# A change to a kernel

A Trainium2 kernel in raw Bass. Each change is traced through the code before it is run; then its result is given, and at the end why.

## The inputs

From the reference program:

~~~python
kernel_name = 'mk_gnn_resnorm_d2_gnn_r8_248d2e'
~~~

The reference program's inputs, by name, type and shape:

~~~text
x: float32 [6250, 256]
src: int32 [200000]
dst: int32 [200000]
edge_type_6: int32 [200000]
edge_type_64: int32 [200000]
L0_gnn_query_emb: float32 [256]
L0_gnn_Wq: float32 [256, 256]
L0_gnn_bq: float32 [256]
L0_gnn_Wk: float32 [256, 256]
L0_gnn_bk: float32 [256]
L0_gnn_Wv: float32 [256, 256]
L0_gnn_bv: float32 [256]
L0_gnn_rel_w: float32 [64, 64]
L0_gnn_Wo: float32 [256, 256]
L0_gnn_bo: float32 [256]
L0_gnn_gamma: float32 [256]
L0_gnn_beta: float32 [256]
L1_gnn_W: float32 [6, 256, 256]
L1_gnn_b: float32 [6, 256]
L1_gnn_in_proj_w: float32 [768, 256]
L1_gnn_in_proj_b: float32 [768]
L1_gnn_attn_out_w: float32 [256, 256]
L1_gnn_attn_out_b: float32 [256]
L1_gnn_proj_w: float32 [256, 256]
L1_gnn_proj_b: float32 [256]
~~~

## The kernel

This version passes the check below. Parts that the changes do not touch are left out, as marked.

~~~python
from contextlib import ExitStack
import concourse.bass as bass
from concourse import mybir
ALU = mybir.AluOpType
# ... lines 5 to 10 stand in the diff
P = 128
N = 6250
E = 200000
D = 256
H = 4
HD = D // H
R6 = 6
# ... lines 18 to 21 left out
BIG = float(2 ** 100)
EPS = 1e-5
NB = -(-N // P)
# ... lines 25 to 33 left out
WN = 21
WR = WN * R6
SBW = 12
# ... lines 37 to 39 left out
IW = 304
C1 = 128
CHUNKS4 = 25
# ... lines 43 to 48 stand in the diff
assert N == NU * UN and K1 >= E // C1 + NW
GB0, GB1 = -(-(NQ + 1) // P), -(-(NW + 1) // P)
class Scope:
# ... lines 52 to 56 left out
    def sb(self, name, shape, dt=F32):
        return self.ctx.enter_context(self.nc.sbuf_tensor(f"{self.tag}_{name}", shape, dt))
    def ps(self, name, shape, dt=F32):
        return self.ctx.enter_context(self.nc.psum_tensor(f"{self.tag}_{name}", shape, dt))
    def sem(self, name):
        if not self.give_back:
            return self.ctx.enter_context(self.nc.semaphore(f"{self.tag}_{name}"))
        self.sems.append(self.nc.alloc_semaphore(f"{self.tag}_{name}"))
        return self.sems[-1]
# ... lines 66 to 70 left out
        self.sem, self.n = sem, 0
# ... lines 72 to 75 left out
def past(i, n):
    return not isinstance(i, int) or i >= n
def prepare_phase(nc, a, t):
# ... lines 79 to 86 stand in the diff
        slot = s.sb("slot", [P, NW], I32)
        ubase = s.sb("ubase", [1, NU, 2], I32)
        seq = s.sb("seq", [P, GB1])
        part = s.sb("part", [P, GB1])
        part_i = s.sb("part_i", [P, GB1], I32)
        unit_i = s.sb("unit_i", [P, GB1], I32)
# ... lines 93 to 102 left out
        pad_i = s.sb("pad_i", [2, EPAD - E], I32)
        heads_i = s.sb("heads_i", [1, HEADS], I32)
# ... lines 105 to 107 left out
        pcol_i = s.sb("pcol_i", [P, 1], I32)
# ... lines 109 to 112 left out
        crow_i = s.sb("crow_i", [P, 2, GB1], I32)
        found_i = s.sb("found_i", [P, GB0 + GB1, 512], I32)
# ... lines 115 to 117 left out
        num_i = s.sb("num_i", [P, GB1 * P], I32)
        shr_i = s.sb("shr_i", [P, GB1 * P], I32)
# ... lines 120 to 125 left out
        step = s.sb("step", [P, G1])
        rng = [s.sb(f"rng{L}", [P, G1]) for L in range(2)]
        e0f = s.sb("e0f", [P, G1])
        e0i = [s.sb(f"e0i{L}", [P, G1], I32) for L in range(2)]
        rngneg = [s.sb(f"rngneg{L}", [P, G1]) for L in range(2)]
        rows_i = s.sb("rows_i", [P, G0, 4, P], I32)
# ... lines 132 to 137 left out
        chunk_f = s.sb("chunk_f", [P, G1])
        chunk_i = s.sb("chunk_i", [P, G1], I32)
        chunk_slot = s.sb("chunk_slot", [P, G1], U16)
# ... lines 141 to 145 left out
        uses = s.sb("uses", [P, G2], U16)
# ... lines 147 to 168 left out
        p_r = [s.ps(f"pr{i}", [P, 512]) for i in range(2)]
# ... lines 170 to 215 left out
        with nc.Block() as block:
            @block.vector
            def _(eng):
                v = nc.vector
                def link(ins):
                    eng.wait_ge(dve.sem, dve.up(ins))
                    return dve.n
# ... lines 223 to 245 left out
                def starts(L):
                    for g in range(GB[L]):
                        at = L * GB0 + g
                        eng.wait_ge(gathered[at], 16)
# ... lines 250 to 258 left out
                def visit_counts():
# ... lines 260 to 262 left out
                    link(v.tensor_scalar(shr_i[:, 0:NW], num_i[:, 0:NW], 7, None, ALU.logical_shift_right))
                    link(v.scalar_tensor_tensor(by_unit(off), by_unit(shr_i), float(C1), firsts(srow),
# ... lines 265 to 268 left out
                    link(v.tensor_tensor(by_unit(num_i), by_unit(junk), firsts(srow), ALU.subtract))
                    link(v.tensor_scalar(num_i[:, 0:NW], num_i[:, 0:NW], 7, None, ALU.logical_shift_right))
                    link(v.scalar_tensor_tensor(tiles[:, 0:NW], num_i[:, 0:NW], 1.0, tbeg[:, 0:NW],
                                                ALU.add, ALU.subtract))
                def chunk_ranges():
                    link(v.tensor_tensor(by_unit(srow), by_unit(sorted_start), firsts(sorted_start), ALU.subtract))
# ... lines 275 to 277 left out
                    link(v.tensor_tensor(ours_beg[:, :], ours_end[:, :], ours[:, :], ALU.subtract))
                def chunk_offsets():
                    link(v.scalar_tensor_tensor(off[:, 0:NW], srow[:, 0:NW], 1.0 / C1, tbeg[:, 0:NW],
                                                ALU.mult, ALU.subtract))
                    link(v.tensor_tensor(by_unit(off), by_unit(off),
                                         ours_beg[:, :].unsqueeze(2).to_broadcast([P, NU, SBW]), ALU.add))
                    link(v.tensor_tensor(doff[:, 0:NW - 1], off[:, 1:NW], off[:, 0:NW - 1], ALU.subtract))
                    link(v.tensor_tensor(srow[:, 0:NW], off[:, 0:NW], tbeg[:, 0:NW], ALU.add))
                def chunk_edges():
                    link(v.scalar_tensor_tensor(ours_edge[:, :], ours_beg[:, :], float(-C1),
                                                by_unit(sorted_start)[:, :, 0], ALU.mult, ALU.add))
                    link(v.tensor_tensor(ours_step[:, 0:NU - 1], ours_edge[:, 1:NU], ours_edge[:, 0:NU - 1],
                                         ALU.subtract))
                    link(v.tensor_scalar(past_f[:, :], step[:, 0:G2], 1.0, None, ALU.add))
                    link(v.memset(tiles[:, NW - 1:NW], float(2 * K1)))
                def places(g):
                    if g < G1:
                        link(v.scalar_tensor_tensor(junk[:, 0:NW - 1], tend[1][:, 0:NW - 1], step[:, g:g + 1],
                                                    doff[:, 0:NW - 1], ALU.is_le, ALU.mult,
                                                    accum_out=chunk_f[:, g:g + 1]))
                    if g < G2:
# ... lines 299 to 301 left out
                def first_of_rows():
                    link(v.scalar_tensor_tensor(edge_f[:, :], step[:, 0:G2], float(C1), edge_f[:, :],
                                                ALU.mult, ALU.add))
                    link(v.tensor_scalar(edge_f[:, :], edge_f[:, :], ours_edge[:, 0:1], float(E), ALU.add, ALU.min))
                    plan["edge"] = link(v.tensor_copy(edge_i[:, :], edge_f[:, :]))
                def last_uses(k):
                    link(v.tensor_scalar(junk[:, 0:NW], srow[:, 0:NW], past_f[:, k:k + 1], 0.0,
                                         ALU.subtract, ALU.min))
                    link(v.scalar_tensor_tensor(junk[:, 0:NW], tiles[:, 0:NW], -1.0, junk[:, 0:NW],
                                                ALU.mult, ALU.max, accum_out=uses_f[:, k:k + 1]))
                def chunk_lists():
# ... lines 313 to 321 stand in the diff
                    product()
                    link(v.tensor_copy(srow[:, 0:P * GB[L]], (p_b, p_rows)[L][:, 0:P * GB[L]]))
                    link(v.tensor_tensor(tiles[:, 0:nr], srow[:, 1:nr + 1], srow[:, 0:nr], ALU.subtract))
                    link(v.tensor_scalar(num_i[:, 0:nr], tiles[:, 0:nr], float(cs - 1), None, ALU.add))
                    link(v.tensor_scalar(shr_i[:, 0:nr], num_i[:, 0:nr], cs.bit_length() - 1, None,
                                         ALU.logical_shift_right))
                    link(v.tensor_scalar(tiles[:, 0:nr], shr_i[:, 0:nr], 1.0, None, ALU.max))
                def sort_units():
# ... lines 330 to 338 left out
                    for k, of in enumerate((off, tiles)):
# ... lines 340 to 343 left out
                    link(v.tensor_scalar(keycol[:, :], t.col[:, 0:1], float(UN), None, ALU.mult))
                    link(v.tensor_scalar(of_unit[:, 2, :], t.iota[0:NU, 0:SBW], float(WN), keycol[0:NU, 0:1],
                                         ALU.mult, ALU.add))
                    for k, to in enumerate((sorted_start, tiles, base)):
# ... lines 348 to 352 left out
                    link(v.memset(base[:, NW:NW + 1], float(-FAR)))
                    first = base[0:1, 0:NW].rearrange("p (u x) -> p u x", x=SBW)[:, :, 0]
                    for e in range(2):
                        link(v.tensor_scalar(ubase[:, :, e], first, float(e * SBW * WN // 2), None, ALU.add))
                def first_edges(L):
# ... lines 358 to 360 left out
                    link(v.tensor_tensor(tbeg[:, 0:nr], tend[L][:, 0:nr], tiles[:, 0:nr], ALU.subtract))
                    link(v.scalar_tensor_tensor(off[:, 0:nr], tbeg[:, 0:nr], float(-cs), begin[:, 0:nr],
                                                ALU.mult, ALU.add))
                    link(v.tensor_tensor(doff[:, 0:nr - 1], off[:, 1:nr], off[:, 0:nr - 1], ALU.subtract))
                    link(v.tensor_scalar(step[:, 0:gk], t.iota[:, 0:gk], float(P), t.col[:, 0:1], ALU.mult, ALU.add))
# ... lines 366 to 421 left out
                def make_rows(L, g):
                    rf = rows_f[g % 2]
                    of = rows_i[:, g % G0, :, :]
                    eng.wait_ge(rows_in[g % G0], 48 if L == 0 else 48 + 32 + (32 if g % G0 < G2 else 0) + 32 * (g // G0))
# ... lines 426 to 441 left out
                def take_rows(L, g):
                    product()
                    for dst, k in ((t.src0, 0),) if L == 0 else ((src1, 0), (row1, 1))[g >= G2:]:
                        link(v.tensor_copy(dst[:, P * g:P * g + P], p_rows[:, P * k:P * k + P]))
                    plan["taken", L, g] = dve.n
# ... lines 447 to 503 left out
            def _(eng):
                eng.iota(pcol_i[:, :], [[0, 1]], base=0, channel_multiplier=1).then_inc(iota_done, 2)
                eng.iota(t.iota_i[:, :], [[1, IW]], base=0, channel_multiplier=0).then_inc(iota_done, 2)
# ... lines 507 to 537 left out
                    eng.wait_ge(dve.sem, plan["read", 0, g])
# ... lines 539 to 545 left out
                    eng.wait_ge(dve.sem, plan["read", 1, g - G0])
# ... lines 547 to 556 left out
                eng.wait_ge(dve.sem, plan["taken", 1, G1 - 1])
# ... lines 558 to 562 left out
            def _(eng):
                STARTS, SPREAD, RANGES, ROWS = (8, 9), 21, (36, 67), (45, 76)
                def of_tables(n):
# ... lines 566 to 573 left out
                    for L in range(2):
                        at = n - RANGES[L]
                        if 0 <= at < len(batches(L)):
                            eng.wait_ge(dve.sem, plan["ranges", L, at])
                            if at:
                                eng.wait_ge(dve.sem, plan["range_taken", L, at - 1])
                            summed(at % 2, batches(L)[at][1])
                        at = n - ROWS[L]
                        if 0 <= at < GK[L]:
                            eng.wait_ge(dve.sem, plan["rows", L, at])
                            if at:
                                eng.wait_ge(dve.sem, plan["taken", L, at - 1])
# ... lines 586 to 588 left out
                def summed(d, many, to=p_b):
# ... lines 590 to 640 left out
            def _(eng):
# ... lines 642 to 661 left out
                def tile(i, par, first, rows):
# ... lines 663 to 677 left out
                    act(kv[par][:, :], p_kv[par][:, :], ACT.Copy).then_inc(kv_done, 1)
# ... lines 679 to 681 left out
                    act(rt[par][:, :, :].rearrange("p w c -> p (w c)"), p_r[par][0:R64, :],
                        ACT.Copy).then_inc(rt_done, 1)
                eng.wait_ge(rel_ps, 1)
                act(rel[:, :], p_r[0][:, 0:R64], ACT.Copy, scale=0.2).then_inc(rel_done, 1)
# ... lines 686 to 689 left out
            def _(eng):
# ... lines 691 to 703 left out
                def load(i, par, first, rows):
                    if not first:
                        eng.wait_ge(x_turned, i - 1)
                    eng.dma_start(x[par][0:rows, :], a["x"][bass.ds(i * P, rows), :]).then_inc(x_in[par], 16)
                    if past(i, 2):
                        store(i - 2, par)
                def store(i, par):
                    eng.wait_ge(kv_done, i + 1)
                    eng.sem_inc(t.sp_on, 1)
                    eng.dma_start(t.kv[bass.ds(i * P, P), :], kv[par][:, :]).then_inc(out_kv[par], 16)
# ... lines 714 to 738 left out
def attend_phase(nc, a, t):
    with ExitStack() as ctx:
        s = Scope(nc, ctx, "at", give_back=True)
        CH = 4
# ... lines 743 to 751 left out
        row = [s.sb(f"row{i}", [P, 2 * CH * C0], BF16) for i in range(4)]
        hot = [s.sb(f"hot{i}", [P, CH * C0]) for i in range(2)]
        col64 = s.sb("col64", [P, 1])
        half = s.sb("half", [P, 1])
# ... lines 756 to 806 left out
        with nc.Block() as block:
# ... lines 808 to 829 left out
            def _(eng):
# ... lines 831 to 843 left out
                def store(w, end, of):
# ... lines 845 to 847 left out
                    eng.dma_start(t.sums0[bass.ds(w * WQ, WQ), :].rearrange("n (h c) -> h n c", h=H),
                                  acc[:, bass.ds(of, 1), :].rearrange("p g c -> p (g c)")).then_inc(stored, 16)
# ... lines 850 to 895 left out
            def _(eng):
# ... lines 897 to 904 left out
                def scores(u, j):
# ... lines 906 to 909 left out
                    for c in range(CH):
                        o = CH * (j % 2) + c
                        at = slice(P * c, P * c + P)
# ... lines 913 to 948 left out
            def _(eng):
                act = nc.scalar.activation
                def load_rows(n, b):
                    if past(n, 4):
                        eng.wait_ge(hot_done, (n - 3) * 2)
                    at = bass.ds(n * 2 * CH * C0, 2 * CH * C0)
                    eng.dma_start(row[b][0:R64, :], t.rows0[1, at].partition_broadcast(R64)).then_inc(row_in[b], 16)
                    eng.dma_start(row[b][R64:P, :], t.rows0[0, at].partition_broadcast(P - R64)).then_inc(row_in[b], 16)
# ... lines 957 to 1013 left out
            def _(eng):
# ... lines 1015 to 1081 left out
                v.tensor_scalar(half[:, :], t.col[:, 0:1], float(R64), float(-R64), ALU.is_ge, ALU.mult).then_inc(setup, 1)
                eng.wait_ge(setup, 1)
                v.tensor_tensor(col64[:, :], half[:, :], t.col[:, 0:1], ALU.add).then_inc(setup, 1)
# ... lines 1085 to 1105 left out
def update_phase(nc, a, t):
    with ExitStack() as ctx:
        s = Scope(nc, ctx, "up")
        R = 3
        MASS, VALUES = 3 * VP - 1, (2 * VP - 1, VP + HD)
        wo, gamma, beta, bo, bv, wr, br = t.wo, t.gamma, t.beta, t.bo, t.bv, t.wr, t.br
# ... lines 1112 to 1129 left out
        y = [s.sb(f"y{i}", [P, D]) for i in range(R)]
        yg = s.sb("yg", [P, D])
        yb = s.sb("yb", [P, D])
# ... lines 1133 to 1139 stand in the diff
        p_x = s.ps("px", [P, 512])
        p_r = [s.ps(f"pr{i}", [P, 512]) for i in range(3)]
        w_in, x_in = t.uw_in, t.ux_in
# ... lines 1143 to 1149 left out
        y_done, x1_done = s.sem("y_done"), s.sem("x1_done")
        x1_out = [s.sem(f"x1_out{i}") for i in range(R)]
        xt_ps = s.sem("xt_ps")
# ... lines 1153 to 1160 stand in the diff
            with eng.Fori(3, NB // R) as k:
                for j in range(R):
                    body(k * R + j, j, k, P)
            body(NB - 1, 0, NB // R, N - (NB - 1) * P)
        assert NB % R == 1
        with nc.Block() as block:
# ... lines 1167 to 1176 stand in the diff
                    eng.dma_start(t.x1[bass.ds(i * P, P), :], x1[b][:, :]).then_inc(x1_out[b], 16)
                def tile(i, b, k, rows):
# ... lines 1179 to 1185 left out
                    if past(i, R):
                        eng.dma_start(x[b][0:rows, :], a["x"][bass.ds(i * P, rows), :]).then_inc(x_in[b], 16)
                    eng.dma_start(sums[b][:, 0:H * VP], t.sums0[bass.ds(i * P, P), :]).then_inc(x_in[b], 16)
                    if past(i, R):
                        eng.dma_start(vown[b][:, :].rearrange("p (b c) -> p b c", c=P),
                                      t.kv[bass.ds(i * P, P), :].rearrange("p (b c) -> p b c", c=P)[:, 0:4:3, :]
# ... lines 1192 to 1198 stand in the diff
                for j in range(NB - STORE, NB):
                    store_rows(j, j % R)
                for b in range(R):
                    eng.wait_ge(x1_out[b], 16 * ((NB + R - 1 - b) // R))
                    eng.wait_ge(tx_out[b], 16 * ((NB + R - 1 - b) // R))
            @block.gpsimd
            def _(eng):
                tt = nc.gpsimd.tensor_tensor
                def affine(i, b):
                    if past(i, 1):
                        eng.wait_ge(outer_step, i * 3 - 1)
                    eng.wait_ge(y_done, i * 2 + 2)
                    tt(yg[:, :], y[b][:, :], gamma[:, :], ALU.mult).then_inc(outer_step, 1)
# ... lines 1212 to 1214 left out
                    tt(yb[:, :], yg[:, :], beta[:, :], ALU.add).then_inc(outer_step, 1)
# ... lines 1216 to 1219 left out
                    tt(z2[b][:, :], yb[:, :], x[b][:, :], ALU.add).then_inc(outer_step, 1)
                def tile(i, b, k, rows):
                    eng.wait_ge(x_in[b], k * 48 + 48)
                    if past(i, R):
                        eng.wait_ge(z_done, i - R + 1)
# ... lines 1225 to 1233 stand in the diff
                    eng.wait_ge(msg_done, i + 1)
                    if past(i, R):
# ... lines 1236 to 1239 left out
                def tile(i, b, k, rows):
# ... lines 1241 to 1246 left out
                    if past(i, TURN):
                        turn_rows(i - TURN, b)
                    if past(i, TIMES):
                        for m in range(2):
                            relate_rows(i - TIMES, (b - TIMES) % R, m)
                    if not (isinstance(i, int) and i == NB - 1):
                        turn_message(i + 1, (b + 1) % R)
                    if past(i, TIMES):
                        relate_rows(i - TIMES, (b - TIMES) % R, 2)
# ... lines 1256 to 1262 left out
                def relate_rows(j, b, m):
                    if m == 0:
                        eng.wait_ge(xt_done, j + 1)
                    if past(j, 1):
                        eng.wait_ge(tx_done, j * 3 - 2 + m)
                    for k in range(2):
                        mm = eng.matmul(p_r[m][:, :], xt[b][:, k, :], wr[:, k, 512 * m:512 * m + 512],
# ... lines 1270 to 1274 left out
                for i in range(NB, NB + TIMES):
                    if i - TURN < NB:
                        turn_rows(i - TURN, (i - TURN) % R)
                    for m in range(3):
                        relate_rows(i - TIMES, (i - TIMES) % R, m)
            @block.scalar
            def _(eng):
# ... lines 1282 to 1285 left out
                def tile(i, b, k, rows):
# ... lines 1287 to 1293 left out
                    for h in range(2):
                        act(msg_t[b][:, h, :], p_t[b][:, P * h:P * h + P], ACT.Identity, bias=bv[:, h:h + 1]
# ... lines 1296 to 1301 stand in the diff
                        eng.wait_ge(tx_ps, (j - R) * 3 + 3)
                    act(xt[b][:, :, :].rearrange("p k n -> p (k n)"), p_x[:, 0:D], ACT.Copy).then_inc(xt_done, 1)
# ... lines 1304 to 1307 left out
                deviation(NB - 1, 0, var0, dev0)
                copy_rows(NB - 3, (NB - 3) % R)
# ... lines 1310 to 1315 stand in the diff
                def values(b):
                    whole = sums[b][:, :]
                    return bass.AP(tensor=whole.tensor, offset=whole.offset + 1,
# ... lines 1319 to 1344 left out
                def sum_rows(i, b):
                    eng.wait_ge(out_ps, i + 1)
                    eng.wait_ge(xb_done, i + 1)
                    if past(i, 1):
                        eng.wait_ge(y_done, i * 2)
# ... lines 1350 to 1361 left out
                def norm(i, m, out, of, dev_done, done):
# ... lines 1363 to 1365 left out
                    v.reciprocal(rdev[:, m:m + 1], dev[:, m:m + 1]).then_inc(done, 1)
                    yield
# ... lines 1368 to 1379 stand in the diff
                    if second:
                        moments(i - 2, 1, z2[b2], outer_step, i * 3 - 3)
                    next(row, None)
                    if first:
                        sum_rows(i - 1, b1)
                    next(row, None)
# ... lines 1386 to 1389 left out
                    next(row, None)
                    if first:
                        variance(i - 1, 0, y_done)
                    next(row, None)
# ... lines 1394 to 1398 left out
                    next(row, None)
                    if past(i - 1, R) and first:
                        eng.wait_ge(outer_step, (i - 1 - R) * 3 + 1)
                    mid = norm(i - 1, 0, y[b1], z, dev0, y_done) if first else iter(())
                    next(mid, None)
                    next(last, None)
# ... lines 1405 to 1411 stand in the diff
                    if rows < P:
                        eng.wait_ge(outer_step, (i - R) * 3 + 3)
# ... lines 1414 to 1418 left out
                each(eng, tile)
                stages(NB, NB % R, NB // R, False, True, True)
# ... lines 1421 to 1427 stand in the diff
        SN = SBW * WN
        SR = SBW * WR
        QP = 4 * WR
        HH = SN // 2
# ... lines 1432 to 1441 stand in the diff
        ends = s.sb("ends", [1, NW], U16)
        slot = s.sb("slot", [1, NW], I32)
# ... lines 1444 to 1451 stand in the diff
        out_b = s.sb("out_b", [P, 2])
        proj_b = s.sb("proj_b", [P, D])
# ... lines 1454 to 1463 left out
        x1 = s.sb("x1", [HH, 2, D])
        xb = s.sb("xb", [HH, 2, D])
# ... lines 1466 to 1473 left out
        shr = s.sb("shr", [P, WR])
        gt = [s.sb(f"gt{i}", [WR, GT]) for i in range(2)]
# ... lines 1476 to 1488 stand in the diff
        p_row = s.ps("prow", [P, 512])
        p_m = s.ps("pm", [P, 512])
# ... lines 1491 to 1494 left out
        x_in = [s.sem(f"x_in{i}") for i in range(XR // 4)]
        landed = s.sem("landed")
        hot = s.sem("hot")
        summed = s.sem("summed")
# ... lines 1499 to 1534 left out
        y_done = s.sem("y_done")
        y_out = s.sem("y_out")
# ... lines 1537 to 1565 left out
        with nc.Block() as block:
            @block.sync
            def _(eng):
# ... lines 1569 to 1583 left out
                eng.dma_start(uses[:, :], t.tables1[9][:, :]).then_inc(tables_in, 16)
                for j, of in enumerate((ends, slot, ubase)):
# ... lines 1586 to 1588 left out
                def store(w, end, of):
# ... lines 1590 to 1592 left out
                    eng.dma_start(t.agg[bass.ds(w * WR, WR), :], acc[:, bass.ds(of, 1), :].rearrange("p g c -> p (g c)")
                                  ).then_inc(stored, 16)
                def stores(n):
                    _, last = nc.values_load_multi_w_load_instructions(
                        ends[0:1, bass.ds(n * 6, 6)], engines=[mybir.EngineType.SP], min_val=1,
                        max_val=K1, skip_runtime_bounds_check_because=why)
                    _, of = nc.values_load_multi_w_load_instructions(
                        slot[0:1, bass.ds(n * 6, 6)], engines=[mybir.EngineType.SP], min_val=0,
                        max_val=AR - 1, skip_runtime_bounds_check_because=why)
# ... lines 1602 to 1608 left out
            def _(eng):
                eng.memset(one[:, :], 1.0).then_inc(made, 1)
                eng.wait_ge(made, 1)
                eng.affine_select(member0[:, :], one[:, :], [[-R6, WN]], ALU.is_ge, 0.0, base=0,
                                  channel_multiplier=1).then_inc(made, 1)
                eng.wait_ge(made, 2)
                eng.affine_select(member[:, :], member0[:, :], [[R6, WN]], ALU.is_ge, 0.0, base=R6 - 1,
# ... lines 1616 to 1618 left out
                def tell_landed(j):
                    eng.wait_ge(x_in[j % (XR // 4)], j // (XR // 4) * 64 + 64)
                    eng.sem_inc(landed, 4)
                for j in range(CHUNKS_OF_ROWS // 4):
                    n = j - XR // 4
                    if n == 0:
                        eng.wait_ge(tables_in, 16 * TABLES)
                    if n >= 0 and n % 2 == 0:
                        last_use = nc.values_load_multi_w_load_instructions(
                            uses[0:1, 4 * n:4 * n + 8], engines=[mybir.EngineType.Pool], min_val=1, max_val=K1,
                            skip_runtime_bounds_check_because=why)[1]
                    of = t.src_head if j < XR // 4 else src
                    for g in range(4 * j, 4 * j + 4):
                        if n >= 0:
# ... lines 1633 to 1639 stand in the diff
                        tell_landed(j - 1)
                tell_landed(CHUNKS_OF_ROWS // 4 - 1)
            @block.tensor
            def _(eng):
# ... lines 1644 to 1659 left out
                at = {}
                def places(k, todo):
                    if todo:
                        regs = nc.values_load_multi_w_load_instructions(
                            place[0:1, bass.ds(todo[0][0], len(todo))], engines=[mybir.EngineType.PE], min_val=0,
                            max_val=XR - 1, skip_runtime_bounds_check_because=why)[1]
                        for (c, q), reg in zip(todo, regs):
                            at[q] = reg
                def sums(k, c, q):
                    if q % 5 == 0:
                        eng.wait_ge(hot, k * (CHUNKS // 5) + q // 5 + 1)
# ... lines 1671 to 1679 stand in the diff
                    if c == 0:
                        eng.wait_ge(xt_done, i * 6 + 2 * piece + 2)
# ... lines 1682 to 1687 left out
                def scores(v, i, x):
# ... lines 1689 to 1695 left out
                    at = slice(WR * x, WR * x + WR)
                    for b in range(2):
                        for e in range(2):
                            rows = slice(HD * e, HD * e + HD)
                            mm = eng.matmul(p_sc[e][0:WR, WR * b:WR * b + WR], qk[rows, b, at],
                                            qk[rows, 2 + b, at], start=False, stop=(b == 1))
# ... lines 1702 to 1810 left out
            def _(eng):
# ... lines 1812 to 1827 left out
                def copy_rows(i, piece, k):
# ... lines 1829 to 1831 left out
                    act(xt[piece][:, k, :], p_row[:, 0:QP], ACT.Copy).then_inc(xt_done, 1)
                def copy_shares(v):
# ... lines 1834 to 1836 left out
                    act(shr[:, :], p_m[:, 0:WR], ACT.Copy).then_inc(shr_done, 1)
                def copy_gt(v, x):
# ... lines 1839 to 1841 left out
                    act(gt[x % 2][:, :].rearrange("p (h n) -> p h n", h=H),
                        p_m[0:WR, 0:P].rearrange("p (h n) -> p h n", h=H)[:, :, 0:WN], ACT.Copy).then_inc(gt_done, 1)
                def copy_u(v, i, x):
# ... lines 1845 to 1847 left out
                    act(ut[:, :, :, WN * x:WN * x + WN],
                        p_m[:, 0:2 * GT].rearrange("p (k h n) -> p k h n", k=2, h=H),
                        ACT.Copy).then_inc(u_done, 1)
                def deviations(i):
                    eng.wait_ge(aggr, i * 2 + 2)
                    act(dev[:, :], mv[:, :, 1], ACT.Sqrt, bias=eps[0:HH, 0:1]).then_inc(dev_done, 1)
# ... lines 1854 to 1875 left out
                def store(i):
                    first = first_nodes(i)
                    eng.wait_ge(y_done, i + 1)
                    for half in range(2):
                        rows = (HH, UN - HH)[half]
                        eng.dma_start(out[bass.ds(first[half], rows), :], y[0:rows, half, :]).then_inc(y_out, 16)
                def take_keeps(k, lo, hi):
# ... lines 1883 to 1897 left out
                    for n in range(lo, hi):
                        o = 5 * n % AR
                        act(kp[:, o:o + 5], keep[:, bass.ds(k * CHUNKS + n * 5, 5)], ACT.Copy).then_inc(kept, 1)
# ... lines 1901 to 1948 left out
                eng.wait_ge(y_out, 32 * NU)
            @block.vector
            def _(eng):
                v_ = nc.vector
                def set_head(n):
                    at = slice(25 * n, 25 * n + 25)
                    v_.tensor_copy(rw[:, at], t.row_head[:, at]).then_inc(rw_set, 1)
# ... lines 1956 to 1967 left out
                def add_sum(k, c, q):
                    eng.wait_ge(summed, c + 1)
# ... lines 1970 to 1973 left out
                    v_.scalar_tensor_tensor(acc[:, q % AR, :], acc[:, (q - 1) % AR, :], kp[0:WR, q % AR:q % AR + 1],
                                            p_a[q % BANKS][0:WR, 0:D], ALU.mult, ALU.add).then_inc(acc_done, 1)
# ... lines 1976 to 2007 left out
                def add_bias(i):
# ... lines 2009 to 2011 left out
                    v_.tensor_tensor(xb[:, :, :], x1[:, :, :], proj_b[0:HH, :].unsqueeze(1).to_broadcast([HH, 2, D]),
                                     ALU.add).then_inc(xb_done, 1)
                def take(i, k):
                    eng.wait_ge(g_ps, i * 3 + k + 1)
                    if k < 2:
                        for j in range(2):
                            of, bias = ((att, qkv_b[:, 4 + j:5 + j]), (hid, out_b[:, j:j + 1]))[k]
                            ins = v_.tensor_scalar(of[:, j, :], p_n[:, SN * j:SN * j + SN], bias, None, ALU.add)
# ... lines 2020 to 2026 stand in the diff
                def moments(i):
                    eng.wait_ge(g_done, i * 3 + 3)
                    if past(i, 1):
                        eng.wait_ge(aggr, i * 2)
                    for half in range(2):
                        v_.bn_stats(stats[:, half, :], z[:, half, :]).then_inc(stat, 1)
                    for half in range(2):
                        eng.wait_ge(stat, i * 2 + 1 + half)
                        if half == 0 and past(i, 1):
                            eng.wait_ge(y_done, i)
                        eng.sem_inc(t.dve_on, 1)
                        v_.bn_aggr(mv[:, half, :], stats[:, half, :]).then_inc(aggr, 1)
                def norm(i):
# ... lines 2040 to 2047 stand in the diff
                    ins.then_inc(y_done, 1)
                def turn(k, r, i, x):
# ... lines 2050 to 2070 left out
                v_.memset(acc[:, AR - 1, :], 0.0).then_inc(acc_zero, 1)
# ... lines 2072 to 2077 left out
                v_.tensor_scalar(member6[:, :], member[:, :], 1.0 / R6, None, ALU.mult)
# ... lines 2079 to 2098 left out
def resnorm_gnn(nc, a, out):
    with ExitStack() as ctx:
        s = Scope(nc, ctx, "g")
        t = Tensors()
        t.pads = {n: nc.dram_tensor(f"pad_{n}", [EPAD], I32, kind="Internal").ap()
                  for n in ("src", "dst", "edge_type_6", "edge_type_64")}
        t.kv = nc.dram_tensor("kv_rows", [NB * P, KV], F32, kind="Internal").ap()
        t.rows0 = nc.dram_tensor("rows0", [2, G0 * P * C0], BF16, kind="Internal").ap()
        t.sums0 = nc.dram_tensor("sums0", [NQ * WQ, H * VP], F32, kind="Internal").ap()
# ... lines 2108 to 2130 stand in the diff
            t.rneed0 = s0.sb("rneed0", [1, G0 * P], U16)
            t.rslot0 = s0.sb("rslot0", [1, G0 * P], I32)
            t.ends0 = s0.sb("ends0", [1, NQ], U16)
            t.slot0 = s0.sb("slot0", [1, NQ], I32)
            prepare_phase(nc, a, t)
            t.wo = s0.sb("wo", [P, 2, D])
            t.gamma, t.beta, t.bo = (s0.sb(n, [P, D]) for n in ("gamma", "beta", "bo"))
            t.bv = s0.sb("bv", [P, 2])
            t.wr = s0.sb("wr", [P, 2, R6 * D])
            t.br = s0.sb("br", [P, R6 * D])
            t.ux = [s0.sb(f"ux{i}", [P, D]) for i in range(3)]
            t.uvown = [s0.sb(f"uvown{i}", [P, D]) for i in range(3)]
# ... lines 2143 to 2151 left out
def kernel(**inputs):
# ... lines 2153 to 2158 left out
    for name in _INS:
        arr = _np.ascontiguousarray(inputs[name])
        arrays[f"in_{name}_dram"] = arr
        aps[name] = nc.dram_tensor(f"in_{name}_dram", arr.shape, _mybir.dt.from_np(arr.dtype),
                                   kind="ExternalInput").ap()
    out = nc.dram_tensor("out_0_dram", (N, D), _mybir.dt.float32, kind="ExternalOutput").ap()
# ... lines 2165 to 2167 left out
~~~

## The check

Each version is built for the chip and then run in the instruction-level simulator with its race detector on. The run must end, and the outputs must be finite and agree with the reference within bounds. A version can fail by a data race, a semaphore race, a deadlock, NaN or inf, wrong values, a read of memory that it has not written, or a refusal by the build. The simulator fills memory that was never written with NaN and refuses most reads of bytes that still belong to an earlier tile.

## Change 1, to the kernel above

~~~diff
--- before.py
+++ after.py
@@ -5,6 +5,7 @@
 ACT = mybir.ActivationFunctionType
 AXX = mybir.AxisListType.X
 F32 = mybir.dt.float32
+F32R = mybir.dt.float32r
 BF16 = mybir.dt.bfloat16
 I32 = mybir.dt.int32
 U16 = mybir.dt.uint16
@@ -43,6 +44,7 @@
 CHUNKS = SBW * CHUNKS4 // 4
 K1 = NU * CHUNKS
 RING1 = 25
+ROWS_RING = 24
 ACCS = 8
 CHUNKS_OF_ROWS = -(-(E // C1 + NU + 1) // 32) * 32
 G0, G1, G2 = -(-K0 // P), -(-(K1 + 24) // P), -(-CHUNKS_OF_ROWS // P)
@@ -79,8 +81,8 @@
     with ExitStack() as ctx:
         s = Scope(nc, ctx, "pre", give_back=True)
         src1 = s.sb("src1", [P, G2 * P], I32)
-        row1 = s.sb("row1", [P, G1 * P])
-        keep = s.sb("keep", [P, G1 * P])
+        row1 = s.sb("row1", [P, G1 * P], BF16)
+        keep = s.sb("keep", [P, G1 * P], BF16)
         need = s.sb("need", [P, G1 * P], U16)
         ends = s.sb("ends", [P, NW], U16)
         before = s.sb("before", [P, NW], I32)
@@ -313,9 +315,10 @@
                     link(v.tensor_scalar(uses[:, :], uses_f[:, :], -1.0, float(K1), ALU.mult, ALU.min))
                     link(v.tensor_tensor(chunk_f[:, :], chunk_f[:, :], step[:, 0:G1], ALU.add))
                     link(v.tensor_scalar(chunk_f[:, :], chunk_f[:, :], float(CHUNKS_OF_ROWS - 1), None, ALU.min))
-                    link(v.tensor_copy(chunk_i[:, :], chunk_f[:, :]))
-                    link(v.tensor_scalar(chunk_i[:, :], chunk_i[:, :], 31, None, ALU.bitwise_and))
-                    link(v.tensor_copy(chunk_slot[:, :], chunk_i[:, :]))
+                    link(v.tensor_scalar(chunk_i[:, :], chunk_f[:, :], 2731.0, None, ALU.mult))
+                    link(v.tensor_scalar(chunk_i[:, :], chunk_i[:, :], 16, None, ALU.logical_shift_right))
+                    link(v.scalar_tensor_tensor(chunk_slot[:, :], chunk_i[:, :], float(-ROWS_RING), chunk_f[:, :],
+                                                ALU.mult, ALU.add))
                     plan["chunk_lists"] = link(v.tensor_scalar(chunk_landed[:, :], chunk_f[:, :], 1.0, None, ALU.add))
                 def tile_counts(L):
                     nr, cs = NR[L], CS[L]
@@ -1133,7 +1136,8 @@
         z2 = [s.sb(f"z2{i}", [P, D]) for i in range(R)]
         x1 = [s.sb(f"x1{i}", [P, D]) for i in range(R)]
         xt = [s.sb(f"xt{i}", [P, 2, P]) for i in range(R)]
-        tx = [s.sb(f"tx{i}", [P, R6 * D]) for i in range(R)]
+        tx = [s.sb(f"tx{i}", [P, R6, D]) for i in range(R)]
+        halves = [s.sb(f"halves{i}", [P, R6, 2, D]) for i in range(R)]
         p_to = [s.ps(f"pto{i}", [P, 512]) for i in range(R)]
         p_t = [p[:, 0:D] for p in p_to]
         p_o = [p[:, D:2 * D] for p in p_to]
@@ -1153,8 +1157,10 @@
         xt_done = s.sem("xt_done")
         tx_ps = s.sem("tx_ps")
         tx_done = s.sem("tx_done")
+        high_done = s.sem("high_done")
+        low_done = s.sem("low_done")
         tx_out = [s.sem(f"tx_out{i}") for i in range(R)]
-        TURN, TIMES, TAKE, STORE = 3, 4, 5, 6
+        TURN, TIMES, TAKE, SPLIT, STORE = 3, 4, 5, 6, 7
         def each(eng, body):
             for j in range(3 * R):
                 body(j, j % R, j // R, P)
@@ -1167,10 +1173,10 @@
             @block.sync
             def _(eng):
                 def store_rows(j, b):
-                    eng.wait_ge(tx_done, j * 3 + 3)
+                    eng.wait_ge(low_done, j * 3 + 3)
                     eng.sem_inc(t.sp_on, 1)
                     eng.dma_start(t.tx[bass.ds(j * (P * R6), P * R6), :].rearrange("(p r) o -> p (r o)", r=R6),
-                                  tx[b][:, :]).then_inc(tx_out[b], 16)
+                                  halves[b][:, :, :, :].rearrange("p r k o -> p (r k o)")).then_inc(tx_out[b], 16)
                 def store(i, b):
                     eng.wait_ge(x1_done, i * 2 + 2)
                     eng.sem_inc(t.sp_on, 1)
@@ -1192,7 +1198,7 @@
                                       ).then_inc(x_in[b], 16)
                         store(i - R, b)
                     if past(i, STORE):
-                        store_rows(i - STORE, b)
+                        store_rows(i - STORE, (b - STORE) % R)
                 each(eng, tile)
                 for i in range(NB - R, NB):
                     store(i, i % R)
@@ -1225,9 +1231,18 @@
                     tt(xb[b][:, :], x[b][:, :], bo[:, :], ALU.add).then_inc(xb_done, 1)
                     if past(i, 1):
                         affine(i - 1, (b - 1) % R)
+                    if past(i, SPLIT):
+                        low_halves(i - SPLIT, (b - SPLIT) % R)
+                def low_halves(j, b):
+                    for m in range(3):
+                        eng.wait_ge(high_done, j * 3 + m + 1)
+                        tt(halves[b][:, 2 * m:2 * m + 2, 1, :], tx[b][:, 2 * m:2 * m + 2, :],
+                           halves[b][:, 2 * m:2 * m + 2, 0, :], ALU.subtract).then_inc(low_done, 1)
                 eng.wait_ge(w_in, 16 * 8)
                 each(eng, tile)
                 affine(NB - 1, (NB - 1) % R)
+                for j in range(NB - SPLIT, NB):
+                    low_halves(j, j % R)
             @block.tensor
             def _(eng):
                 def turn_message(i, b):
@@ -1296,6 +1311,15 @@
                             ).then_inc(msg_t_done, 1)
                     if past(i, TURN):
                         copy_rows(i - TURN, b)
+                    if past(i, SPLIT):
+                        high_halves(i - SPLIT, (b - SPLIT) % R, k + (b - SPLIT) // R)
+                def high_halves(j, b, uses):
+                    for m in range(3):
+                        eng.wait_ge(tx_done, j * 3 + m + 1)
+                        if m == 0 and past(j, R):
+                            eng.wait_ge(tx_out[b], uses * 16)
+                        act(halves[b][:, 2 * m:2 * m + 2, 0, :].bitcast(F32R), tx[b][:, 2 * m:2 * m + 2, :],
+                            ACT.Copy).then_inc(high_done, 1)
                 def copy_rows(j, b):
                     eng.wait_ge(xt_ps, j + 1)
                     if past(j, R):
@@ -1310,6 +1334,8 @@
                 deviation(NB - 1, 1, var1, dev1)
                 copy_rows(NB - 2, (NB - 2) % R)
                 copy_rows(NB - 1, (NB - 1) % R)
+                for j in range(NB - SPLIT, NB):
+                    high_halves(j, j % R, j // R)
             @block.vector
             def _(eng):
                 v = nc.vector
@@ -1368,12 +1394,12 @@
                     eng.wait_ge(done, i * 2 + 1)
                     v.tensor_scalar(out[:, :], of[:, :], mv[:, m, 0:1], rdev[:, m:m + 1], ALU.subtract,
                                     ALU.mult).then_inc(done, 1)
-                def take_rows(j, b, uses, m):
+                def take_rows(j, b, m):
                     eng.wait_ge(tx_ps, j * 3 + m + 1)
-                    if m == 0 and past(j, R):
-                        eng.wait_ge(tx_out[b], uses * 16)
-                    v.tensor_tensor(tx[b][:, 512 * m:512 * m + 512], p_r[m][:, :], br[:, 512 * m:512 * m + 512],
-                                    ALU.add).then_inc(tx_done, 1)
+                    if past(j, R):
+                        eng.wait_ge(low_done, (j - R) * 3 + m + 1)
+                    v.tensor_tensor(tx[b][:, 2 * m:2 * m + 2, :].rearrange("p r o -> p (r o)"), p_r[m][:, :],
+                                    br[:, 512 * m:512 * m + 512], ALU.add).then_inc(tx_done, 1)
                 def stages(i, b, k, mean, first, second):
                     b1, b2 = (b - 1) % R, (b - 2) % R
                     row = mean_row(i, b, k) if mean else iter(())
@@ -1405,7 +1431,7 @@
                     next(mid, None)
                     if past(i, TAKE):
                         for m in range(3):
-                            take_rows(i - TAKE, (b - TAKE) % R, k + (b - TAKE) // R, m)
+                            take_rows(i - TAKE, (b - TAKE) % R, m)
                 def slot_uses(i, k, b):
                     return k if b == 2 else k - 1
                 def tile(i, b, k, rows):
@@ -1421,7 +1447,7 @@
                 stages(NB + 1, (NB + 1) % R, (NB + 1) // R, False, False, True)
                 for j in range(NB + 2 - TAKE, NB):
                     for m in range(3):
-                        take_rows(j, j % R, j // R, m)
+                        take_rows(j, j % R, m)
 def relate_mix_phase(nc, a, out, t):
     with ExitStack() as ctx:
         s = Scope(nc, ctx, "rm")
@@ -1432,10 +1458,10 @@
         GT = H * WN
         AHEAD, WEIGH, GATHER, NODE = 4, 2, 3, 3
         LEAD = SBW + 8
-        BANKS, XR, OR, AR, IR = 3, 32, 15, 25, 75
+        BANKS, XR, OR, AR, IR = 3, ROWS_RING, 15, 25, 75
         src = s.sb("src", [P, G2 * P], I32)
-        row = s.sb("row", [P, G1 * P])
-        keep = s.sb("keep", [P, G1 * P])
+        row = s.sb("row", [P, G1 * P], BF16)
+        keep = s.sb("keep", [P, G1 * P], BF16)
         need = s.sb("need", [1, G1 * P // 5, 2], U16)
         place = s.sb("place", [1, G1 * P], U16)
         uses = s.sb("uses", [1, G2 * P], U16)
@@ -1444,8 +1470,8 @@
         ubase = s.sb("ubase", [1, 2 * NU], I32)
         rw = s.sb("rw", [P, IR])
         kp = s.sb("kp", [P, AR])
-        xg = s.sb("xg", [P, XR, D])
-        oh = s.sb("oh", [P, OR, WR])
+        xg = s.sb("xg", [P, XR, 2, D])
+        oh = s.sb("oh", [P, OR, WR], F32R)
         acc = s.sb("acc", [WR, AR, D])
         wt = s.sb("wt", [P, 2, 10, P])
         qkv_b = s.sb("qkv_b", [P, 6])
@@ -1476,13 +1502,13 @@
         srow = s.sb("srow", [WR, SBW, D])
         ut = s.sb("ut", [P, 2, H, SN])
         att = s.sb("att", [P, 2, SN])
-        hid = s.sb("hid", [P, 2, SN])
+        hid = att
         z = s.sb("z", [HH, 2, D])
         stats = s.sb("stats", [HH, 2, 6])
         mv = s.sb("mv", [HH, 2, 2])
         dev = s.sb("dev", [HH, 2])
         rdev = s.sb("rdev", [HH, 2])
-        y = s.sb("y", [HH, 2, D])
+        y = z
         p_a = [s.ps(f"pa{i}", [P, 512]) for i in range(BANKS)]
         p_sc = [s.ps(f"psc{e}", [P, 512]) for e in range(2)]
         p_q = s.ps("pq", [P, 512])
@@ -1633,7 +1659,7 @@
                             eng.wait_ge(summed, last_use[g % 8])
                             eng.sem_inc(t.pool_on, 1)
                         eng.indirect_dma_start(
-                            out=xg[:, g % XR, :], out_offset=None, in_=t.tx,
+                            out=xg[:, g % XR, :, :].rearrange("p k c -> p (k c)"), out_offset=None, in_=t.tx,
                             in_offset=bass.IndirectOffsetOnAxis(ap=of[:, g:g + 1], axis=0),
                         ).then_inc(x_in[j % (XR // 4)], 16)
                     if j:
@@ -1671,9 +1697,11 @@
                         eng.wait_ge(kept, k * (CHUNKS // 5) + q // 5 + 1)
                     if past(c, BANKS):
                         eng.wait_ge(acc_done, c - BANKS + 1)
-                    eng.matmul(p_a[q % BANKS][0:WR, 0:D], oh[:, q % OR, :],
-                               xg[:, bass.ds(at[q], 1), :].rearrange("p g c -> p (g c)"), start=True, stop=True
-                               ).then_inc(summed, 1)
+                    for half in (1, 0):
+                        mm = eng.matmul(p_a[q % BANKS][0:WR, 0:D], oh[:, q % OR, :],
+                                        xg[:, bass.ds(at[q], 1), half, :].rearrange("p g c -> p (g c)").bitcast(F32R),
+                                        start=(half == 1), stop=(half == 0))
+                    mm.then_inc(summed, 1)
                 def queries_keys(i, j):
                     c, piece = j % 4, j // 4
                     n = i * 12 + j
@@ -2020,7 +2048,7 @@
                     else:
                         eng.wait_ge(xb_done, i + 1)
                         if past(i, 1):
-                            eng.wait_ge(y_done, i)
+                            eng.wait_ge(y_out, i * 32)
                         ins = v_.tensor_tensor(z[:, :, :].rearrange("p h c -> p (h c)"), p_n[0:HH, 0:2 * D],
                                                xb[:, :, :].rearrange("p h c -> p (h c)"), ALU.add)
                     ins.then_inc(g_done, 1)
@@ -2040,8 +2068,6 @@
                     eng.wait_ge(dev_done, i + 1)
                     v_.reciprocal(rdev[:, :], dev[:, :]).then_inc(rdev_done, 1)
                     eng.wait_ge(rdev_done, i + 1)
-                    if past(i, 1):
-                        eng.wait_ge(y_out, i * 32)
                     for half in range(2):
                         ins = v_.tensor_scalar(y[:, half, :], z[:, half, :], mv[:, half, 0:1], rdev[:, half:half + 1],
                                                ALU.subtract, ALU.mult)
@@ -2108,23 +2134,23 @@
         t.q0 = nc.dram_tensor("q0", [NQ * P, P], F32, kind="Internal").ap()
         t.r0 = nc.dram_tensor("r0", [NQ * R64, P], F32, kind="Internal").ap()
         t.tables1 = [nc.dram_tensor(f"tables1_{k}", [P if k < 3 else 1, width], dt, kind="Internal").ap()
-                     for k, (dt, width) in enumerate(((I32, G2 * P), (F32, G1 * P), (F32, G1 * P), (U16, G1 * P),
+                     for k, (dt, width) in enumerate(((I32, G2 * P), (BF16, G1 * P), (BF16, G1 * P), (U16, G1 * P),
                                                       (U16, NW), (I32, NW), (I32, 2 * NU),
                                                       (U16, G1 * P), (U16, G1 * P), (U16, G2 * P)))]
         t.x1 = nc.dram_tensor("x1_rows", [NB * P, D], F32, kind="Internal").ap()
-        t.tx = nc.dram_tensor("tx_rows", [NB * P * R6, D], F32, kind="Internal").ap()
+        t.tx = nc.dram_tensor("tx_rows", [NB * P * R6, 2 * D], F32, kind="Internal").ap()
         t.agg = nc.dram_tensor("agg_rows", [NW * WR, D], F32, kind="Internal").ap()
-        t.iota_i = s.sb("iota_i", [P, IW], I32)
         t.iota = s.sb("iota", [P, IW])
         t.col = s.sb("col", [P, 1])
         t.ident = s.sb("ident", [P, P])
         t.ident_b = s.sb("ident_b", [P, P], BF16)
-        t.ones = s.sb("ones", [P, P])
         t.src_head = s.sb("src_head", [P, 50], I32)
         t.row_head = s.sb("row_head", [P, 50])
         t.pool_on, t.pe_on, t.dve_on, t.sp_on = (s.sem(n) for n in ("pool_on", "pe_on", "dve_on", "sp_on"))
         with ExitStack() as layer0:
             s0 = Scope(nc, layer0, "g0")
+            t.iota_i = s0.sb("iota_i", [P, IW], I32)
+            t.ones = s0.sb("ones", [P, P])
             t.src0 = s0.sb("src0", [P, G0 * P], I32)
             t.fresh0 = s0.sb("fresh0", [P, 2 * G0 * P])
             t.need0 = s0.sb("need0", [1, G0 * P], U16)
~~~

### Trace

1. The diff, in order:
 - `F32R` and `ROWS_RING = 24` are added.
 - `row1`, `keep` (prepare) become BF16.
 - `chunk_slot` becomes chunk mod 24 by multiply and shift.
 - update: `tx` is reshaped, `halves` is added (3 x [P,6,2,256]), with semaphores `high_done`, `low_done` and depths SPLIT 6, STORE 7.
 - `store_rows` waits for `low_done`; gpsimd gains `low_halves`, scalar gains `high_halves`; `take_rows` waits for `low_done` instead of `tx_out`.
 - relate: XR 24; `row`, `keep` BF16; `xg` [P,24,2,256]; `oh` F32R; `hid = att`; `y = z`; the gather carries 512 floats; two F32R matmuls per sum; the `y_out` wait moves into `take`.
 - DRAM: BF16 tables, `t.tx` of width 2*D. `iota_i`, `ones` move to `s0`.

2. Modulo. Is c - 24*((c*2731)>>16) right? UN is at most 252 and 6250 = 25*250, so NU=25, and CHUNKS_OF_ROWS is 1588 rounded up to 1600. The largest c, 1599, gives 4366869, below 2^24, so the fp32 product is exact. For c=24q+r the product is 65536q+8q+2731r; at r=23, q=66 the remainder is at most 63341, below 65536. So the quotient is q, and slots are 0..23. `chunk_f` is unchanged before `chunk_landed` reads it. Each instruction goes through `link`, which orders the in-place shift. An int32 operand beside fp32 already occurs with `shr_i`.

3. BF16 tables. Rows inside a window are 0..125, exact in bf16. Larger magnitudes round monotonically and cannot fall on 0..125. DRAM tables 1 and 2 and the SBUF `row`, `keep` are all BF16, so the plain DMAs do not cast. `act(kp[...], keep[...], ACT.Copy)` converts. The lines writing `keep` and `t.row_head` are left out.

4. Ring of 24 on gpsimd. XR//4=6 semaphores; j=0..5 use `src_head` columns 0..23. At j=6, n=0 waits for `tables_in`. `last_use` loads uses[4n:4n+8] for even n; g-24 and g agree mod 8, so `last_use[g % 8]` is uses[g-24]. At j=399, n=393; the last load, at n=392, ends at 1576, within 1664. `x_in[j%6] >= j//6*64+64` matches four DMAs of 16, and group j-1 is told before its semaphore is used again.
 Can it block? Group j needs sums through chunk 4j-21, whose group j-6 was told after group j-5 was issued. `need` is sampled once per five tiles, against roughly twenty chunks of ring. `uses` counts tiles at or below a chunk, so slot reuse waits for every reader. The exact scalar wait, in `take_keeps`, is not printed.

5. Update, tile reuse. NB=49. At i=9 (k=3,b=0): high(3,0), uses = 3+(-6)//3 = 1, waiting for `tx_out[0] >= 16`, which is store 0. At i=47 (k=15,b=2): j=41, uses 15+(-4)//3=13, and 41//3=13. At i=48: j=42, uses 14. DVE overwrites `tx` of j-3 only after `low_done` of that third; low ran after high through `high_done`, so both readers are finished. Low's write to `halves` follows high's `tx_out` wait. The removed DVE wait on `tx_out` protected bytes that the store no longer reads.

6. Cycles in the steady state. DVE stage i takes j=i-5 and needs low(i-8), in gpsimd tile i-2. That needs high(i-8) of ACT tile i-2, which needs tx(i-8) from DVE stage i-3 and store(i-11). Sync tile i stores i-7, whose low is in gpsimd tile i-1. All point back. In gpsimd, `affine` precedes `low_halves`, so stage i's need for affine(i-2) is met before that tile blocks.

7. The tail. ACT runs copy_rows 46, 47, 48 before high(43). DVE take(46) waits for low(43). Does copy_rows(48) need take(46)? PE at i=51 runs turn_rows(48) before relate_rows(47); before it, at i=50, relate_rows(46) needs `tx_done` of 45, taken in stages(50) with low(42) from gpsimd tile 48. copy_rows(48) needs `tx_ps` 138, which is relate 45. So high(43) is reached, then low(43), then take(46). high(46) waits for store 43, for which sync needs only low(43). Low 43..48, high 43..48 and store_rows 42..48 cover everything, and `tx_out` finals 17, 16, 16 hold.

8. Layout. The store writes (r k o) with 512 floats per row; the gather reads 512 into [2,D]; `half` 0 is the rounded high part and 1 the remainder. The low part has few significant bits, so a further rounding of it is tiny. `oh` presumably holds exact 0/1. Both matmuls share the operand and bank: half 1 has start, half 0 has stop, with a single `summed` increment on the second. MATMULs complete in program order, as the Trainium skill's TensorE page states, so that increment covers both reads. The low half and the gather write plain F32 later read as F32R; the Trainium skill does not state a producer rule for that.

9. `hid = att`. take(i,1) waits for `g_ps` i*3+2, the product that consumed `att`; writing there follows those reads. Next `att` follows `g_ps` (i+1)*3+1, after the third product read `hid`. Closed, given PE order.

10. `y = z`. norm(i) works elementwise in place after `bn_stats`. take(i,2) waits for `y_out` 32*i: both stores of units 0..i-1, and no later store can exist, since `store(i)` needs `y_done` i+1. That also implies the old `y_done` i. It could block if ACT placed store(i-1) behind deviations(i); the order is left out.

11. Space. Relate: `xg` +16384; tables -7680, `hid` -2016, `y` -2048, moved -1728: net +2912 bytes. Update: `halves` +36864. Totals cannot be formed. Use of `t.ones` after layer0 is unseen; relate makes its own `one`.

12. Weighing: no printed line yields a fault. The riskiest new access is the in-place `z` reuse, closed by `eng.wait_ge(y_out, i * 32)`; the riskiest order is the update tail, closed by turn_rows(48) preceding relate_rows(47). Residual doubt lies in space, the F32R producer and the ACT order of `store`. The forecast is a pass.

Verdict before the run: it passes the check (chance of passing: 76 in 100).

### Result

The version passed the check. It also gave the right result on a Trainium2 chip.

## Why change 1 passed

A near version read memory that it had not written, or went out of bounds:

~~~text
RuntimeError: Attempt to read data for sbuf tensor up_halves1 (id: 210) accessed memory that's potentially conflicting with
  - at_rec (line 60, 
~~~

From that version to this one:

~~~diff
--- before.py
+++ after.py
@@ -1199,5 +1199,5 @@
                         store(i - R, b)
                     if past(i, STORE):
-                        store_rows(i - STORE, b)
+                        store_rows(i - STORE, (b - STORE) % R)
                 each(eng, tile)
                 for i in range(NB - R, NB):
~~~

The place most easily broken is the new row store on the sync queue. `STORE` went from 6 to 7. With `R = 3`, a lag of 6 leaves the buffer index equal to `b`, but a lag of 7 does not.

At i=7, b=1, the stored tile is j=0, whose halves are in `halves[0]`. `(b - STORE) % R` gives (1-7)%3 = 0. At i=47, b=2, j=40 and the index is 1 = 40%3. The wait `eng.wait_ge(low_done, j * 3 + 3)` then covers the six row blocks of the buffer that the DMA reads: each `low_done` increment follows the matching `high_done`.

The near version passed plain `b`. Its first store, at i=7, waits only for `low_done` 3, which is tile 0, yet reads `halves[1]`. Tile 1's halves are written in tile 7 of the scalar and gpsimd queues, and nothing orders them before that DMA. The message names a read of `up_halves1` whose bytes still conflict with `at_rec`, a buffer of the attend phase by its name. That is likely this first store. Even a late read would have put tile 1's rows in tile 0's place (not run).

The rule comes from the code (lag modulo ring) and from the checker's stated refusal of an earlier tile's bytes.

The trace in hindsight. The forecast was right. Steps 5 to 7 carried the update phase: the `tx` and `halves` reuse waits, the backward-pointing cycle and the tail all recount. It did miss the check that the near version shows to matter: step 6 says "Sync tile i stores i-7" without computing which `halves` buffer is passed, and step 12 ranks `z` reuse as the riskiest access instead.

Step 4's scalar wait, step 9's product order, step 10's place of `store` in the scalar queue and step 11's totals rested on left-out lines; step 8 presumed exact 0/1 in `oh`. The result settles that the build found space, accepted the F32R operands, and that neither the ring of 24 nor the `y_out` wait hung in that run; the chip result was also right.

To carry over. When a pipeline lag changes from a multiple of the ring size to another value, recompute the buffer index passed at each lagged call, and check that the semaphore waited for covers that very buffer.
